# A change to a kernel

A Trainium2 kernel in raw Bass. Each change is traced through the code before it is run; then its result is given, and at the end why.

## The inputs

From the reference program:

~~~python
kernel_name = 'mk_gnn_resnorm_d1_gnn_r64_162c45'
_drawn_inputs = setup_inputs
def setup_inputs(seed: int=0):
    np.random.seed(seed)
    _w = jnp.asarray
    def _rec_inputs():
        import jax
        import jax.numpy as jnp
        _gk = jax.random.key(seed)
        x = -0.0003713 + 1 * jax.random.normal(jax.random.fold_in(_gk, 1), (100000, 128), jnp.float32)
        src = jax.random.randint(jax.random.fold_in(_gk, 2), (50000,), 0, 100000, jnp.int32)
        dst = jax.random.randint(jax.random.fold_in(_gk, 3), (50000,), 0, 100000, jnp.int32)
        _o = jnp.argsort(dst, stable=True)
        src = src[_o]
        dst = dst[_o]
        edge_weight = jax.random.uniform(jax.random.fold_in(_gk, 12), (50000,), jnp.float32, 0.0, 1)
        return (x, src, dst, edge_weight)
    x, src, dst, edge_weight = _rec_inputs()
    def _L0_gnn_setup():
        import jax, jax.numpy as jnp
        import numpy as np
        N = 100000
        E = 12500
        D = 128
        key = jax.random.key(seed)
        ks = jax.random.split(key, 12)
        s = lambda fan_in: 1.0 / np.sqrt(fan_in)
        return {'h': jax.random.normal(ks[0], (N, D), dtype=jnp.float32), 'w': jax.random.uniform(ks[1], (E,), dtype=jnp.float32), 'src': jax.random.randint(ks[2], (E,), 0, N, dtype=jnp.int32), 'dst': jax.random.randint(ks[3], (E,), 0, N, dtype=jnp.int32), 'W1': jax.random.uniform(ks[4], (2 * D + 1, D), jnp.float32, -s(2 * D + 1), s(2 * D + 1)), 'b1': jnp.zeros((D,), jnp.float32), 'W2': jax.random.uniform(ks[5], (D, D), jnp.float32, -s(D), s(D)), 'b2': jnp.zeros((D,), jnp.float32), 'U1': jax.random.uniform(ks[6], (2 * D, D), jnp.float32, -s(2 * D), s(2 * D)), 'c1': jnp.zeros((D,), jnp.float32), 'U2': jax.random.uniform(ks[7], (D, D), jnp.float32, -s(D), s(D)), 'c2': jnp.zeros((D,), jnp.float32)}
    _L0_gnn_all = _L0_gnn_setup()
    _L0_gnn_in = {k: v for k, v in _L0_gnn_all.items() if k in ('W1', 'b1', 'W2', 'b2', 'U1', 'c1', 'U2', 'c2')}
    del _L0_gnn_all
    return {'x': x, 'src': src, 'dst': dst, 'edge_weight': edge_weight, 'L0_gnn_W1': _L0_gnn_in['W1'], 'L0_gnn_b1': _L0_gnn_in['b1'], 'L0_gnn_W2': _L0_gnn_in['W2'], 'L0_gnn_b2': _L0_gnn_in['b2'], 'L0_gnn_U1': _L0_gnn_in['U1'], 'L0_gnn_c1': _L0_gnn_in['c1'], 'L0_gnn_U2': _L0_gnn_in['U2'], 'L0_gnn_c2': _L0_gnn_in['c2']}
def setup_inputs(seed=0):
    import zlib
    import numpy as np
    out = dict(_drawn_inputs(seed))
    spreads = {'L0_gnn_b1': (0.0, 2.0),
     'L0_gnn_b2': (0.0, 0.725),
     'L0_gnn_c1': (0.0, 0.1),
     'L0_gnn_c2': (0.0, 0.1)}
    factors = {'edge_weight': 48.452, 'L0_gnn_W1': 2.964}
    for name, (base, spread) in spreads.items():
        noise = np.random.default_rng([zlib.crc32(name.encode()), seed]).standard_normal(out[name].shape)
        drawn = base * np.exp(spread * noise) if base else spread * noise
        out[name] = jnp.asarray(drawn.astype(out[name].dtype))
    for name, factor in factors.items():
        out[name] = (out[name] * factor).astype(out[name].dtype)
    return out
~~~

## The kernel

This version passes the check below. Parts that the changes do not touch are left out, as marked.

~~~python
import numpy as np
import concourse.bass as bass
from concourse import mybir
from contextlib import ExitStack
P = 128
def build(nc, x, src, dst, edge_weight, W1, b1, W2, b2, U1, c1, U2, c2, out):
    f32, bf16, i32 = mybir.dt.float32, mybir.dt.bfloat16, mybir.dt.int32
    ALU, ACT = mybir.AluOpType, mybir.ActivationFunctionType
    ds = bass.ds
    N, D = x.shape
    E = src.shape[0]
    assert D == P
    EB = 512
    G = EB // P
    STEPS = -(-E // EB)
# ... lines 16 to 24 stand in the diff
    REST = E - FULL * P
    CF = FULL // P
    RF = FULL - CF * P
    SKIP = 1 << 20
    NEG = -3.0e38
    EPS = 1e-5
    with ExitStack() as ctx:
        def sb(name, shape, dt=f32):
            return ctx.enter_context(nc.sbuf_tensor(name, shape, dt))
        def sem(name):
# ... lines 35 to 40 stand in the diff
        b1c, b2c, c1c, c1e, eps = (sb(n, [P, 1]) for n in ("b1c", "b2c", "c1c", "c1e", "eps"))
        ident = sb("ident", [P, P])
        row2 = sb("row2", [1, 2, D])
        part2 = sb("part2", [1, 3, 2, D], bf16)
        c2rep = sb("c2rep", [1, 3, G, D], bf16)
        wc9 = sb("wc9", [P, D], bf16)
        c23 = sb("c23", [P, G * D], bf16)
# ... lines 48 to 66 stand in the diff
        xnT = sb("xnT", [P, 2, EB])
        hn = sb("hn", [P, 2, EB])
        stats = sb("stats", [P, 3, G, 6])
        mv = sb("mv", [P, 3, G, 2])
        std = sb("std", [P, 3, G])
        rstd = sb("rstd", [P, 3, G])
        def bank(name):
            return ctx.enter_context(nc.psum_tensor(name, [P, EB], f32))
        pXs = bank("pXs")
        pXdH = bank("pXdH")
        pMU = bank("pMU")
        pZe = bank("pZe")
        pXn = bank("pXn")
        pHn = bank("pHn")
        pZn = [bank("pZn0"), bank("pZn1")]
        zeroed = sem("zeroed")
        ident_ok = sem("ident_ok")
        weights_in = sem("weights_in")
# ... lines 85 to 90 stand in the diff
        parts_in = sem("parts_in")
        scratch_out = sem("scratch_out")
        tables_T = sem("tables_T")
        b2u_done = sem("b2u_done")
        tables_ok = sem("tables_ok")
        c1e_ok = sem("c1e_ok")
        xn_in = [sem(f"xn_in{k}") for k in range(RING)]
# ... lines 98 to 106 stand in the diff
        e_h2 = sem("e_h2")
        e_z = sem("e_z")
        n_xT = sem("n_xT")
        n_h = sem("n_h")
        n_z = sem("n_z")
# ... lines 112 to 116 left out
        stat_ok = sem("stat_ok")
        var_ok = sem("var_ok")
# ... lines 119 to 272 stand in the diff
                    for j in range(G):
                        last = nc.tensor.transpose(bk[:, j * P:(j + 1) * P], t[:, u, j, :], ident[:, :])
                last.then_inc(e_xT, 1)
            def transpose_nodes(i, u, b):
# ... lines 277 to 280 left out
                for j in range(G):
                    last = nc.tensor.transpose(pXn[:, j * P:(j + 1) * P], xn[:, u, b * G + j, :], ident[:, :])
                last.then_inc(n_xT, 1)
            def message_hidden(i, u):
                step = RING * i + u
                pe.wait_ge(aux_in[u], 32 * (i + 1))
                pe.wait_ge(xsT_ok, step + 1)
                pe.wait_ge(xdT_ok, step + 1)
                nc.tensor.matmul(pXdH[:, :], wc9[:, :], w9[:, u, :], start=True, stop=False)
                nc.tensor.matmul(pXdH[:, :], w1a[:, :], xsT[:, :], start=False, stop=False)
                nc.tensor.matmul(pXdH[:, :], w1b[:, :], xdT[:, :], start=False, stop=True).then_inc(e_h1, 1)
            def messages(i, u):
                pe.wait_ge(h1_ok, RING * i + u + 1)
                nc.tensor.matmul(pMU[:, :], w2[:, :], h1[:, :], start=True, stop=True).then_inc(e_msg, 1)
            def update_hidden(i, u):
                pe.wait_ge(agg_ok, RING * i + u + 1)
                nc.tensor.matmul(pMU[:, :], u1a[:, :], xdT[:, :], start=True, stop=False)
                nc.tensor.matmul(pMU[:, :], u1b[:, :], agg[:, u % 2, :], start=False, stop=True).then_inc(e_h2, 1)
            def updates(bk, hT, done):
                nc.tensor.matmul(bk[:, :], ones[:, :], c23[:, :], start=True, stop=False)
                for j in range(G):
                    last = nc.tensor.matmul(bk[:, j * P:(j + 1) * P], hT[:, j * P:(j + 1) * P], u2[:, :],
                                            start=False, stop=(j == G - 1))
                last.then_inc(done, 1)
            def node_hidden(i, u, b):
                pe.wait_ge(xnT_ok, 2 * (RING * i + u) + b + 1)
                nc.tensor.matmul(pHn[:, :], u1a[:, :], xnT[:, b, :], start=True, stop=True).then_inc(n_h, 1)
            def node_updates(i, u, b, first):
                step = RING * i + u
                pe.wait_ge(hn_ok, 2 * step + b + 1)
                if not first:
                    pe.wait_ge(added, 3 * (step - 1) + b + 1)
                updates(pZn[b], hn[:, b, :], n_z)
            def edge_updates(i, u, first):
                step = RING * i + u
                pe.wait_ge(h2_ok, step + 1)
                if not first:
                    pe.wait_ge(added, 3 * (step - 1) + 3)
                updates(pZe, h2[:, :], e_z)
            def step_of(i, u, first=False, last=False):
                j, v = i + (u + 1) // RING, (u + 1) % RING
                message_hidden(i, u)
                transpose_nodes(i, u, 1)
                node_hidden(i, u, 0)
                messages(i, u)
                node_updates(i, u, 0, first)
                node_hidden(i, u, 1)
                update_hidden(i, u)
                node_updates(i, u, 1, first)
                if not last:
                    transpose_edges(j, v)
                    transpose_nodes(j, v, 0)
                edge_updates(i, u, first)
            pe.wait_ge(c1e_ok, 1)
            pe.wait_ge(parts_in, 16 * 12)
            transpose_edges(0, 0)
# ... lines 337 to 347 stand in the diff
            act.dma_start(row2[0:1, 1, :], c2.rearrange("(a d) -> a d", a=1)).then_inc(rows_in, 16)
            for t, a in ((w1a, W1[0:D, :]), (w1b, W1[D:2 * D, :]), (w2, W2[:, :]), (u1a, U1[0:D, :]),
                         (u1b, U1[D:2 * D, :]), (u2, U2[:, :])):
# ... lines 351 to 360 left out
            cr = "(c r l) -> r c l"
            act.dma_start(mask_d.rearrange(cr, r=P, l=P), maskr[:, :, :]).then_inc(scratch_out, 16)
# ... lines 363 to 396 stand in the diff
                node_relu(i, u, 0)
                node_relu(i, u, 1)
                root(i, u, 0)
                act.wait_ge(e_h2, step + 1)
                nc.scalar.activation(h2[:, :], pMU[:, :], ACT.Relu, bias=c1e[:, :]).then_inc(h2_ok, 1)
# ... lines 402 to 433 stand in the diff
            def link(ins):
# ... lines 435 to 440 stand in the diff
            nc.vector.memset(wc9[:, :], 0.0)
# ... lines 442 to 447 stand in the diff
                for a in range(3):
                    link(nc.vector.tensor_copy(part[:, a], rest))
                    if a < 2:
# ... lines 451 to 462 stand in the diff
            three_parts(wp, wrow[:, :, :])
            dve.wait_ge(chain, links[0])
            dve.nop(nofuse=True)
            dve.sem_inc(scratch_ok, 1)
            dve.wait_ge(rows_in, 32)
            three_parts(part2, row2[:, :, :])
# ... lines 469 to 501 stand in the diff
                for g in range(G):
                    last = nc.vector.bn_stats(stats[:, b, g, :], z[:, g, :])
                last.then_inc(stat_ok, 1)
                dve.wait_ge(stat_ok, batch + 1)
                dve.nop(nofuse=True)
                for g in range(G):
                    last = nc.vector.bn_aggr(mv[:, b, g, :], stats[:, b, g, :])
# ... lines 509 to 515 stand in the diff
                for g in range(G):
# ... lines 517 to 534 stand in the diff
_INS = ['x', 'src', 'dst', 'edge_weight', 'L0_gnn_W1', 'L0_gnn_b1', 'L0_gnn_W2', 'L0_gnn_b2',
        'L0_gnn_U1', 'L0_gnn_c1', 'L0_gnn_U2', 'L0_gnn_c2']
def kernel(**inputs):
# ... lines 538 to 541 left out
    for name in _INS:
        a = np.ascontiguousarray(inputs[name])
        arrays[f"in_{name}_dram"] = a
        args.append(nc.dram_tensor(f"in_{name}_dram", a.shape, mybir.dt.from_np(a.dtype), kind="ExternalInput").ap())
    x = inputs['x']
    args.append(nc.dram_tensor("out_0_dram", x.shape, mybir.dt.float32, kind="ExternalOutput").ap())
# ... lines 548 to 550 left out
~~~

## The check

Each version is built for the chip and then run in the instruction-level simulator with its race detector on. The run must end, and the outputs must be finite and agree with the reference within bounds. A version can fail by a data race, a semaphore race, a deadlock, NaN or inf, wrong values, a read of memory that it has not written, or a refusal by the build. The simulator fills memory that was never written with NaN and refuses most reads of bytes that still belong to an earlier tile.

## Change 1, to the kernel above

~~~diff
--- before.py
+++ after.py
@@ -16,9 +16,13 @@
     NB = 2 * EB
     assert -(-N // NB) == STEPS
     RING = 4
-    ROUNDS = STEPS // RING
-    LEFT = STEPS - ROUNDS * RING
-    assert 1 <= LEFT < RING
+    LONG = 8
+    LAG = LONG - 1
+    AHEAD = 2
+    LEFT = STEPS % LONG
+    ROUNDS = STEPS // LONG
+    PE_ROUNDS = STEPS // RING
+    assert LONG == 2 * RING and 1 <= LEFT < RING
     CH = -(-E // (P * P))
     EP = CH * P * P
     FULL = E // P
@@ -35,6 +39,8 @@
             return ctx.enter_context(nc.semaphore(name))
         mask_d = nc.dram_tensor("mask_d", (EP,), bf16).ap()
         wpart_d = nc.dram_tensor("wpart_d", (9, EP), bf16).ap()
+        src_d, dst_d = (nc.dram_tensor(n, (E, 1), i32).ap() for n in ("src_d", "dst_d"))
+        w_d = nc.dram_tensor("w_d", (E, 1), i32).ap()
         last_d = nc.dram_tensor("last_d", (STEPS, P, G * D), f32).ap()
         w1a, w1b, w2 = sb("w1a", [P, D]), sb("w1b", [P, D]), sb("w2", [P, D])
         u1a, u1b, u2 = sb("u1a", [P, D]), sb("u1b", [P, D]), sb("u2", [P, D])
@@ -48,19 +54,34 @@
         ones = sb("ones", [P, P], bf16)
         ints = sb("ints", [P, 4, CH, P], i32)
         wrow = sb("wrow", [P, CH, P])
-        srcf, dstf, lastf, scf = (sb(n, [P, CH * P]) for n in ("srcf", "dstf", "lastf", "scf"))
+        srcf, dstf, lastf, nowf, latef = (sb(n, [P, CH * P]) for n in ("srcf", "dstf", "lastf", "nowf", "latef"))
+        limit = sb("limit", [P, CH * P], i32)
+        flagp = sb("flagp", [P, 2])
+        ones1 = sb("ones1", [P, 1])
+        flags = sb("flags", [1, 2], i32)
         maskr = sb("maskr", [P, CH, P], bf16)
         wp = sb("wp", [P, 3, CH, P], bf16)
-        src_t, dst_t, sc_t = (sb(n, [P, CH * P], i32) for n in ("src_t", "dst_t", "sc_t"))
+        src_t, dst_t, now_t, late_t = (sb(n, [P, CH * P], i32) for n in ("src_t", "dst_t", "now_t", "late_t"))
+        CW = E // 16
+        assert CW * 16 == E
+        chunk = sb("chunk", [P, CW], i32)
+        chunk_pos = sb("chunk_pos", [P, CW])
+        before = sb("before", [P, CW])
+        place = sb("place", [P, CH * P])
+        place_i = sb("place_i", [P, CH * P], i32)
+        count = sb("count", [P, CH * P])
+        rank = sb("rank", [P, CH * P])
+        moved = sb("moved", [P, 4], i32)
         gi = sb("gi", [P, RING, 2, G], i32)
-        si = sb("si", [P, RING, G], i32)
+        si = sb("si", [P, LONG, G], i32)
+        li = sb("li", [P, RING, G], i32)
         xs = sb("xs", [P, RING, G, D])
         xd = sb("xd", [P, RING, G, D])
         mk = sb("mk", [P, RING, EB], bf16)
         w9 = sb("w9", [P, RING, EB], bf16)
         xn = sb("xn", [P, RING, 2 * G, D])
         on = sb("on", [P, RING, 2 * G, D])
-        oe = sb("oe", [P, RING, G, D])
+        oe = sb("oe", [P, LONG, G, D])
         rs = sb("rs", [P, RING, G, D])
         xsT, xdT, h1, h2 = (sb(n, [P, EB]) for n in ("xsT", "xdT", "h1", "h2"))
         agg = sb("agg", [P, 2, EB])
@@ -85,6 +106,7 @@
         rows_in = sem("rows_in")
         ints_in = sem("ints_in")
         chain = sem("chain")
+        sort_chain = sem("sort_chain")
         indices_ok = sem("indices_ok")
         scratch_ok = sem("scratch_ok")
         parts_ok = sem("parts_ok")
@@ -98,9 +120,10 @@
         aux_in = [sem(f"aux_in{k}") for k in range(RING)]
         gathered = [sem(f"gathered{k}") for k in range(RING)]
         on_out = [sem(f"on_out{k}") for k in range(RING)]
-        oe_out = [sem(f"oe_out{k}") for k in range(RING)]
+        oe_out = [sem(f"oe_out{k}") for k in range(LONG)]
         gi_ok = sem("gi_ok")
         si_ok = sem("si_ok")
+        li_ok = sem("li_ok")
         e_xT = sem("e_xT")
         e_h1 = sem("e_h1")
         e_msg = sem("e_msg")
@@ -119,154 +142,229 @@
         std_ok = sem("std_ok")
         rstd_ok = sem("rstd_ok")
         norm_ok = sem("norm_ok")
+        scattered = [sem(f"scattered{k}") for k in range(LONG)]
         rs_in = [sem(f"rs_in{k}") for k in range(RING)]
-        scattered = [sem(f"scattered{k}") for k in range(RING)]
+        late_out = [sem(f"late_out{k}") for k in range(RING)]
+        iota_ok = sem("iota_ok")
+        flag_in = sem("flag_in")
+        flag_sum = sem("flag_sum")
+        flag_ok = sem("flag_ok")
+        chunk_free = sem("chunk_free")
+        chunk_in = sem("chunk_in")
+        compared = sem("compared")
+        counted = sem("counted")
+        moved_free = sem("moved_free")
+        moved_ok = sem("moved_ok")
+        moved_out = sem("moved_out")
+        sorted_in = sem("sorted_in")
         NW = 10
         block = ctx.enter_context(nc.Block())
         @block.sync
         def _(sp):
+            cr = "(c r l) -> r c l"
+            def load_edges(src, dst, weight, done):
+                for k, (a, off) in enumerate(((src, 0), (dst, 0), (dst, -1), (dst, 1))):
+                    c0 = 1 if off < 0 else 0
+                    sp.dma_start(ints[:, k, c0:CF, :],
+                                 a[c0 * P * P + off:CF * P * P + off].rearrange(cr, r=P, l=P)).then_inc(done, 16)
+                    sp.dma_start(ints[0:RF, k, CF, :],
+                                 a[CF * P * P + off:FULL * P + off].rearrange("(r l) -> r l", l=P)
+                                 ).then_inc(done, 16)
+                    n = REST - 1 if off > 0 else REST
+                    sp.dma_start(ints[RF:RF + 1, k, CF, 0:n],
+                                 a[FULL * P + off:FULL * P + off + n].rearrange("(r l) -> r l", r=1)
+                                 ).then_inc(done, 16)
+                sp.dma_start(ints[1:P, 2, 0, :],
+                             dst[P - 1:P * P - 1].rearrange("(r l) -> r l", l=P)).then_inc(done, 16)
+                sp.dma_start(ints[0:1, 2, 0, 1:P], dst[0:P - 1].rearrange("(r l) -> r l", r=1)).then_inc(done, 16)
+                wr = wrow[:, :, :].bitcast(i32)
+                sp.dma_start(wr[:, 0:CF, :], weight[0:CF * P * P].rearrange(cr, r=P, l=P)).then_inc(done, 16)
+                sp.dma_start(wr[0:RF, CF, :],
+                             weight[CF * P * P:FULL * P].rearrange("(r l) -> r l", l=P)).then_inc(done, 16)
+                sp.dma_start(wr[RF:RF + 1, CF, 0:REST],
+                             weight[FULL * P:E].rearrange("(r l) -> r l", r=1)).then_inc(done, 16)
             sp.wait_ge(zeroed, 1)
-            cr = "(c r l) -> r c l"
-            for k, (a, off) in enumerate(((src, 0), (dst, 0), (dst, -1), (dst, 1))):
-                c0 = 1 if off < 0 else 0
-                sp.dma_start(ints[:, k, c0:CF, :],
-                             a[c0 * P * P + off:CF * P * P + off].rearrange(cr, r=P, l=P)).then_inc(ints_in, 16)
-                sp.dma_start(ints[0:RF, k, CF, :],
-                             a[CF * P * P + off:FULL * P + off].rearrange("(r l) -> r l", l=P)).then_inc(ints_in, 16)
-                n = REST - 1 if off > 0 else REST
-                sp.dma_start(ints[RF:RF + 1, k, CF, 0:n],
-                             a[FULL * P + off:FULL * P + off + n].rearrange("(r l) -> r l", r=1)).then_inc(ints_in, 16)
-            sp.dma_start(ints[1:P, 2, 0, :],
-                         dst[P - 1:P * P - 1].rearrange("(r l) -> r l", l=P)).then_inc(ints_in, 16)
-            sp.dma_start(ints[0:1, 2, 0, 1:P], dst[0:P - 1].rearrange("(r l) -> r l", r=1)).then_inc(ints_in, 16)
-            sp.dma_start(wrow[:, 0:CF, :], edge_weight[0:CF * P * P].rearrange(cr, r=P, l=P)).then_inc(ints_in, 16)
-            sp.dma_start(wrow[0:RF, CF, :],
-                         edge_weight[CF * P * P:FULL * P].rearrange("(r l) -> r l", l=P)).then_inc(ints_in, 16)
-            sp.dma_start(wrow[RF:RF + 1, CF, 0:REST],
-                         edge_weight[FULL * P:E].rearrange("(r l) -> r l", r=1)).then_inc(ints_in, 16)
-            def first_node(i, u):
-                last = isinstance(i, int) and RING * i + u == STEPS - 1
-                return N - NB if last else (RING * i + u) * NB
-            def node_load(i, u, reused):
-                k, step = u, RING * i + u
-                if reused:
+            load_edges(src, dst, edge_weight.bitcast(i32), ints_in)
+            sp.wait_ge(flag_ok, 1)
+            unsorted = sp.value_load(flags[0:1, 0:1])
+            with sp.If(unsorted > 0):
+                with sp.Fori(0, E // CW) as c:
+                    sp.wait_ge(chunk_free, c + 1)
+                    sp.dma_start(chunk[:, :], dst[ds(c * CW, CW)].rearrange("(a e) -> a e", a=1)
+                                 .broadcast_to([P, CW])).then_inc(chunk_in, 16)
+                sp.wait_ge(moved_out, 16 * 3 * CH * P)
+                load_edges(*(t.rearrange("e a -> (e a)") for t in (src_d, dst_d, w_d)), sorted_in)
+            def node_load(i, u):
+                k, step, turn = u % RING, LONG * i + u, 2 * i + u // RING
+                first = step * NB
+                if isinstance(i, int):
+                    first = min(first, N - NB)
+                if not isinstance(i, int) or turn > 0:
                     sp.wait_ge(added, 3 * (step - RING) + 2)
-                sp.dma_start(xn[:, k], x[ds(first_node(i, u), NB), :].rearrange("(p g) d -> p g d", p=P)
+                sp.dma_start(xn[:, k], x[ds(first, NB), :].rearrange("(p g) d -> p g d", p=P)
                              ).then_inc(xn_in[k], 16)
-            def aux_load(i, u, reused):
-                k, step = u, RING * i + u
-                if reused:
+            def aux_load(i, u):
+                k, step, turn = u % RING, LONG * i + u, 2 * i + u // RING
+                if not isinstance(i, int) or turn > 0:
                     sp.wait_ge(agg_ok, step - RING + 1)
                 sp.dma_start(mk[:, k], mask_d[ds(step * EB, EB)].rearrange("(a e) -> a e", a=1)
                              .broadcast_to([P, EB])).then_inc(aux_in[k], 16)
                 sp.dma_start(w9[0:9, k], wpart_d[:, ds(step * EB, EB)]).then_inc(aux_in[k], 16)
             def stores(i, u):
-                k, step = u, RING * i + u
+                k, step = u % RING, LONG * i + u
                 sp.wait_ge(norm_ok, 3 * step + 3)
-                if isinstance(step, int) and step == STEPS - 1:
-                    for j in range(RING):
-                        sp.wait_ge(on_out[j], 16 * (ROUNDS + (j < LEFT - 1)))
-                sp.dma_start(out[ds(first_node(i, u), NB), :].rearrange("(p g) d -> p g d", p=P), on[:, k]
-                             ).then_inc(on_out[k], 16)
+                p0 = (step * NB - (N - NB)) // (2 * G) if isinstance(i, int) and (step + 1) * NB > N else 0
+                sp.dma_start(out[ds(step * NB, NB - p0 * 2 * G), :].rearrange("(p g) d -> p g d", g=2 * G),
+                             on[p0:P, k]).then_inc(on_out[k], 16)
                 sp.dma_start(last_d[ds(step, 1)].rearrange("a p f -> (a p) f"),
-                             oe[:, k].rearrange("p g d -> p (g d)")).then_inc(oe_out[k], 16)
-            node_load(0, 0, False)
-            node_load(0, 1, False)
+                             oe[:, u].rearrange("p g d -> p (g d)")).then_inc(oe_out[u], 16)
+            assert (STEPS * NB - N) % (2 * G) == 0
+            node_load(0, 0)
+            node_load(0, 1)
             sp.wait_ge(scratch_out, 16 * 10)
-            aux_load(0, 0, False)
-            aux_load(0, 1, False)
-            def step_of(i, u, reused):
-                j, v = i + (u + 2) // RING, (u + 2) % RING
-                if not (isinstance(i, int) and RING * j + v >= STEPS):
-                    node_load(j, v, reused)
-                    aux_load(j, v, reused)
+            aux_load(0, 0)
+            aux_load(0, 1)
+            def step_of(i, u):
+                j, v = i + (u + 2) // LONG, (u + 2) % LONG
+                if not isinstance(i, int) or LONG * j + v < STEPS:
+                    node_load(j, v)
+                    aux_load(j, v)
                 stores(i, u)
-            for u in range(RING):
-                step_of(0, u, u + 2 >= RING)
+            for u in range(LONG):
+                step_of(0, u)
             with sp.Fori(1, ROUNDS - 1) as i:
-                for u in range(RING):
-                    step_of(i, u, True)
-            for u in range(RING):
-                step_of(ROUNDS - 1, u, True)
+                for u in range(LONG):
+                    step_of(i, u)
+            for u in range(LONG):
+                step_of(ROUNDS - 1, u)
             for u in range(LEFT):
-                step_of(ROUNDS, u, True)
-            for j in range(RING):
+                step_of(ROUNDS, u)
+            for j in range(LONG):
                 sp.wait_ge(oe_out[j], 16 * (ROUNDS + (j < LEFT)))
-            def row_load(i, u, reused):
-                if reused:
-                    sp.wait_ge(scattered[u], 16 * G * i)
+                sp.wait_ge(scattered[j], 16 * G * (ROUNDS + (j < LEFT)))
+            def row_load(i, u):
+                if not isinstance(i, int) or i > 0:
+                    sp.wait_ge(late_out[u], 16 * G * i)
                 sp.dma_start(rs[:, u].rearrange("p g d -> p (g d)"),
                              last_d[ds(RING * i + u, 1)].rearrange("a p f -> (a p) f")).then_inc(rs_in[u], 16)
-            for u in range(RING):
-                row_load(0, u, False)
-            with sp.Fori(1, ROUNDS) as i:
+            sp.wait_ge(flag_ok, 2)
+            late = sp.value_load(flags[0:1, 1:2])
+            with sp.If(late > 0):
                 for u in range(RING):
-                    row_load(i, u, True)
-            for u in range(LEFT):
-                row_load(ROUNDS, u, True)
-            for j in range(RING):
-                sp.wait_ge(scattered[j], 16 * G * (ROUNDS + (j < LEFT)))
+                    row_load(0, u)
+                with sp.Fori(1, STEPS // RING) as i:
+                    for u in range(RING):
+                        row_load(i, u)
+                for u in range(STEPS % RING):
+                    row_load(STEPS // RING, u)
+                for j in range(RING):
+                    sp.wait_ge(late_out[j], 16 * G * (STEPS // RING + (j < STEPS % RING)))
         @block.gpsimd
         def _(pool):
             pool.memset(ident[:, :], 0.0).then_inc(ident_ok, 1)
             pool.wait_ge(ident_ok, 1)
             pool.affine_select(out=ident[:, :], in_=ident[:, :], compare_op=ALU.not_equal, fill=1.0, base=0,
                                pattern=[[-1, P]], channel_multiplier=1).then_inc(ident_ok, 1)
-            def gathers(i, u, reused):
-                step = RING * i + u
+            for c in range(CH):
+                pool.iota(limit[:, c * P:(c + 1) * P], pattern=[[0, P]],
+                          base=(c * P + 1) * (NB // G) + AHEAD * NB, channel_multiplier=NB // G)
+                pool.iota(place_i[:, c * P:(c + 1) * P], pattern=[[1, P]], base=c * P * P, channel_multiplier=P)
+            pool.iota(chunk[:, :], pattern=[[1, CW]], base=0, channel_multiplier=0).then_inc(iota_ok, 1)
+            pool.wait_ge(flag_ok, 1)
+            unsorted = pool.value_load(flags[0:1, 0:1])
+            with pool.If(unsorted > 0):
+                pool.sem_inc(moved_free, 1)
+                with pool.Fori(0, CH * P) as c:
+                    pool.wait_ge(moved_ok, c + 1)
+                    pool.nop(nofuse=True)
+                    for k, t in ((1, src_d), (2, dst_d), (3, w_d)):
+                        pool.indirect_dma_start(t[:, :], bass.IndirectOffsetOnAxis(ap=moved[:, 0:1], axis=0),
+                                                moved[:, k:k + 1], None, bounds_check=E - 1, oob_is_err=False
+                                                ).then_inc(moved_out, 16)
+                    pool.wait_ge(moved_out, (c + 1) * 48)
+                    pool.nop(nofuse=True)
+                    pool.sem_inc(moved_free, 1)
+            def gathers(i, u):
+                k, step, turn = u % RING, LONG * i + u, 2 * i + u // RING
+                reused = not isinstance(i, int) or turn > 0
                 pool.wait_ge(gi_ok, step + 1)
                 if reused:
                     pool.wait_ge(e_xT, step - RING + 1)
                 pool.nop(nofuse=True)
                 for j in range(G):
-                    pool.indirect_dma_start(xs[:, u, j, :], None, x[:, :],
-                                            bass.IndirectOffsetOnAxis(ap=gi[:, u, 0, j:j + 1], axis=0)
-                                            ).then_inc(gathered[u], 16)
+                    pool.indirect_dma_start(xs[:, k, j, :], None, x[:, :],
+                                            bass.IndirectOffsetOnAxis(ap=gi[:, k, 0, j:j + 1], axis=0)
+                                            ).then_inc(gathered[k], 16)
                 if reused:
                     pool.wait_ge(added, 3 * (step - RING) + 3)
                     pool.nop(nofuse=True)
                 for j in range(G):
-                    pool.indirect_dma_start(xd[:, u, j, :], None, x[:, :],
-                                            bass.IndirectOffsetOnAxis(ap=gi[:, u, 1, j:j + 1], axis=0)
-                                            ).then_inc(gathered[u], 16)
-            for u in range(RING):
-                gathers(0, u, False)
+                    pool.indirect_dma_start(xd[:, k, j, :], None, x[:, :],
+                                            bass.IndirectOffsetOnAxis(ap=gi[:, k, 1, j:j + 1], axis=0)
+                                            ).then_inc(gathered[k], 16)
+            def scatters(i, u):
+                step = LONG * i + u
+                pool.wait_ge(si_ok, step + 1)
+                pool.wait_ge(norm_ok, 3 * step + 3)
+                if not isinstance(i, int) or step + AHEAD < STEPS:
+                    pool.wait_ge(on_out[(u + AHEAD) % RING], 16 * (2 * i + (u + AHEAD) // RING + 1))
+                pool.nop(nofuse=True)
+                for j in range(G):
+                    pool.indirect_dma_start(out[:, :], bass.IndirectOffsetOnAxis(ap=si[:, u, j:j + 1], axis=0),
+                                            oe[:, u, j, :], None, bounds_check=N - 1, oob_is_err=False
+                                            ).then_inc(scattered[u], 16)
+            for u in range(LAG):
+                gathers(0, u)
+            for j in range(AHEAD):
+                pool.wait_ge(on_out[j], 16)
+            gathers(0, LAG)
+            scatters(0, 0)
             with pool.Fori(1, ROUNDS) as i:
-                for u in range(RING):
-                    gathers(i, u, True)
+                for u in range(LONG):
+                    gathers(i, u)
+                    scatters(i - (u < LAG), (u - LAG) % LONG)
             for u in range(LEFT):
-                gathers(ROUNDS, u, True)
-            for j in range(RING):
-                pool.wait_ge(on_out[j], 16 * (ROUNDS + (j < LEFT)))
-            def scatters(i, u):
-                pool.wait_ge(si_ok, RING * i + u + 1)
+                gathers(ROUNDS, u)
+                scatters(ROUNDS - 1, (u - LAG) % LONG)
+            for step in range(STEPS - LAG, STEPS):
+                scatters(step // LONG, step % LONG)
+            for j in range(LONG):
+                pool.wait_ge(scattered[j], 16 * G * (ROUNDS + (j < LEFT)))
+            def late_scatters(i, u):
+                pool.wait_ge(li_ok, RING * i + u + 1)
                 pool.wait_ge(rs_in[u], 16 * (i + 1))
                 pool.nop(nofuse=True)
                 for j in range(G):
-                    pool.indirect_dma_start(out[:, :], bass.IndirectOffsetOnAxis(ap=si[:, u, j:j + 1], axis=0),
+                    pool.indirect_dma_start(out[:, :], bass.IndirectOffsetOnAxis(ap=li[:, u, j:j + 1], axis=0),
                                             rs[:, u, j, :], None, bounds_check=N - 1, oob_is_err=False
-                                            ).then_inc(scattered[u], 16)
-            for u in range(RING):
-                scatters(0, u)
-            with pool.Fori(1, ROUNDS) as i:
-                for u in range(RING):
-                    scatters(i, u)
-            for u in range(LEFT):
-                scatters(ROUNDS, u)
-            for j in range(RING):
-                pool.wait_ge(scattered[j], 16 * G * (ROUNDS + (j < LEFT)))
+                                            ).then_inc(late_out[u], 16)
+            pool.wait_ge(flag_ok, 2)
+            late = pool.value_load(flags[0:1, 1:2])
+            with pool.If(late > 0):
+                with pool.Fori(0, STEPS // RING) as i:
+                    for u in range(RING):
+                        late_scatters(i, u)
+                for u in range(STEPS % RING):
+                    late_scatters(STEPS // RING, u)
+                for j in range(RING):
+                    pool.wait_ge(late_out[j], 16 * G * (STEPS // RING + (j < STEPS % RING)))
         @block.tensor
         def _(pe):
             pe.wait_ge(weights_in, 16 * NW)
             nc.tensor.matmul(pZe[:, 0:1], u1b[:, :], b2c[:, :], start=True, stop=True).then_inc(b2u_done, 1)
+            for k in range(2):
+                pe.wait_ge(flag_in, k + 1)
+                nc.tensor.matmul(pHn[0:1, k:k + 1], flagp[:, k:k + 1], ones1[:, :], start=True, stop=True
+                                 ).then_inc(flag_sum, 1)
             pe.wait_ge(ident_ok, 2)
             pe.wait_ge(indices_ok, 1)
-            for bk, t in ((pXs, srcf), (pXdH, dstf), (pMU, scf)):
+            for bk, t in ((pXs, srcf), (pXdH, dstf), (pMU, nowf), (pXn, latef)):
                 for c in range(CH):
                     nc.tensor.transpose(bk[:, c * P:(c + 1) * P], t[:, c * P:(c + 1) * P], ident[:, :]
                                         ).then_inc(tables_T, 1)
             pe.wait_ge(zeroed, 1)
-            pe.wait_ge(tables_ok, 3)
+            pe.wait_ge(tables_ok, 4)
+            pe.wait_ge(flag_ok, 2)
             def transpose_edges(i, u):
                 pe.wait_ge(gathered[u], 16 * 2 * G * (i + 1))
                 for bk, t in ((pXs, xs), (pXdH, xd)):
@@ -337,11 +435,11 @@
             transpose_nodes(0, 0, 0)
             for u in range(RING):
                 step_of(0, u, first=(u == 0))
-            with pe.Fori(1, ROUNDS) as i:
+            with pe.Fori(1, PE_ROUNDS) as i:
                 for u in range(RING):
                     step_of(i, u)
             for u in range(LEFT):
-                step_of(ROUNDS, u, last=(u == LEFT - 1))
+                step_of(PE_ROUNDS, u, last=(u == LEFT - 1))
         @block.scalar
         def _(act):
             act.dma_start(row2[0:1, 0, :], W1[2 * D:2 * D + 1, :]).then_inc(rows_in, 16)
@@ -363,34 +461,39 @@
             for c in range(3):
                 for a in range(3):
                     act.dma_start(wpart_d[3 * c + a].rearrange(cr, r=P, l=P), wp[:, a]).then_inc(scratch_out, 16)
-            def gather_rows(i, u, reused):
-                if reused:
-                    act.wait_ge(gathered[u], 16 * 2 * G * i)
-                col = (RING * i + u) * G
-                nc.scalar.copy(gi[:, u, 0, :], src_t[:, ds(col, G)])
-                nc.scalar.copy(gi[:, u, 1, :], dst_t[:, ds(col, G)]).then_inc(gi_ok, 1)
-            act.wait_ge(tables_ok, 3)
+            def gather_rows(i, u):
+                k, turn = u % RING, 2 * i + u // RING
+                if not isinstance(i, int) or turn > 0:
+                    act.wait_ge(gathered[k], 16 * 2 * G * turn)
+                col = (LONG * i + u) * G
+                nc.scalar.copy(gi[:, k, 0, :], src_t[:, ds(col, G)])
+                nc.scalar.copy(gi[:, k, 1, :], dst_t[:, ds(col, G)]).then_inc(gi_ok, 1)
+            def scatter_rows(i, u):
+                if not isinstance(i, int) or i > 0:
+                    act.wait_ge(scattered[u], 16 * G * i)
+                nc.scalar.copy(si[:, u, :], now_t[:, ds((LONG * i + u) * G, G)]).then_inc(si_ok, 1)
+            act.wait_ge(tables_ok, 4)
             for u in range(RING):
-                gather_rows(0, u, False)
+                gather_rows(0, u)
             act.wait_ge(c1e_ok, 1)
             act.wait_ge(weights_in, 16 * NW)
             def edge_rows_T(i, u):
-                step = RING * i + u
+                step = LONG * i + u
                 act.wait_ge(e_xT, step + 1)
                 nc.scalar.copy(xsT[:, :], pXs[:, :]).then_inc(xsT_ok, 1)
                 nc.scalar.copy(xdT[:, :], pXdH[:, :]).then_inc(xdT_ok, 1)
             def node_rows_T(i, u, b):
-                act.wait_ge(n_xT, 2 * (RING * i + u) + b + 1)
+                act.wait_ge(n_xT, 2 * (LONG * i + u) + b + 1)
                 nc.scalar.copy(xnT[:, b, :], pXn[:, :]).then_inc(xnT_ok, 1)
             def node_relu(i, u, b):
-                act.wait_ge(n_h, 2 * (RING * i + u) + b + 1)
+                act.wait_ge(n_h, 2 * (LONG * i + u) + b + 1)
                 nc.scalar.activation(hn[:, b, :], pHn[:, :], ACT.Relu, bias=c1c[:, :]).then_inc(hn_ok, 1)
             def root(i, u, b):
-                act.wait_ge(var_ok, 3 * (RING * i + u) + b + 1)
+                act.wait_ge(var_ok, 3 * (LONG * i + u) + b + 1)
                 nc.scalar.activation(std[:, b, :], mv[:, b, :, 1], ACT.Sqrt, bias=eps[:, :]).then_inc(std_ok, 1)
-            def step_of(i, u, last=False, copies=True):
-                step = RING * i + u
-                j, v = i + (u + 1) // RING, (u + 1) % RING
+            def step_of(i, u, last=False):
+                step = LONG * i + u
+                j, v = i + (u + 1) // LONG, (u + 1) % LONG
                 act.wait_ge(e_h1, step + 1)
                 nc.scalar.activation(h1[:, :], pXdH[:, :], ACT.Relu, bias=b1c[:, :]).then_inc(h1_ok, 1)
                 node_rows_T(i, u, 1)
@@ -402,32 +505,36 @@
                 if not last:
                     edge_rows_T(j, v)
                     node_rows_T(j, v, 0)
-                if copies:
-                    gather_rows(i + 1, u, True)
+                scatter_rows(i, u)
+                if not isinstance(i, int) or LONG * i + u + RING < STEPS:
+                    gather_rows(i + (u + RING) // LONG, (u + RING) % LONG)
                 root(i, u, 1)
                 root(i, u, 2)
             edge_rows_T(0, 0)
             node_rows_T(0, 0, 0)
-            for u in range(RING):
+            for u in range(LONG):
                 step_of(0, u)
             with act.Fori(1, ROUNDS - 1) as i:
+                for u in range(LONG):
+                    step_of(i, u)
+            for u in range(LONG):
+                step_of(ROUNDS - 1, u)
+            for u in range(LEFT):
+                step_of(ROUNDS, u, last=(u == LEFT - 1))
+            def late_rows(i, u):
+                if not isinstance(i, int) or i > 0:
+                    act.wait_ge(late_out[u], 16 * G * i)
+                nc.scalar.copy(li[:, u, :], late_t[:, ds((RING * i + u) * G, G)]).then_inc(li_ok, 1)
+            act.wait_ge(flag_ok, 2)
+            late = act.value_load(flags[0:1, 1:2])
+            with act.If(late > 0):
                 for u in range(RING):
-                    step_of(i, u)
-            for u in range(RING):
-                step_of(ROUNDS - 1, u, copies=(u < LEFT))
-            for u in range(LEFT):
-                step_of(ROUNDS, u, last=(u == LEFT - 1), copies=False)
-            def scatter_rows(i, u, reused):
-                if reused:
-                    act.wait_ge(scattered[u], 16 * G * i)
-                nc.scalar.copy(si[:, u, :], sc_t[:, ds((RING * i + u) * G, G)]).then_inc(si_ok, 1)
-            for u in range(RING):
-                scatter_rows(0, u, False)
-            with act.Fori(1, ROUNDS) as i:
-                for u in range(RING):
-                    scatter_rows(i, u, True)
-            for u in range(LEFT):
-                scatter_rows(ROUNDS, u, True)
+                    late_rows(0, u)
+                with act.Fori(1, STEPS // RING) as i:
+                    for u in range(RING):
+                        late_rows(i, u)
+                for u in range(STEPS % RING):
+                    late_rows(STEPS // RING, u)
         @block.vector
         def _(dve):
             links = [0]
@@ -435,6 +542,11 @@
                 links[0] += 1
                 ins.then_inc(chain, 1)
                 dve.wait_ge(chain, links[0])
+            sort_links = [0]
+            def sort_link(ins):
+                sort_links[0] += 1
+                ins.then_inc(sort_chain, 1)
+                dve.wait_ge(sort_chain, sort_links[0])
             nc.vector.memset(ints[:, 0], 0)
             nc.vector.memset(ints[:, 1:4], -1)
             nc.vector.memset(wrow[:, :, :], 0.0)
@@ -442,6 +554,8 @@
             nc.vector.memset(c23[:, :], 0.0)
             nc.vector.memset(w9[:, :, :], 0.0)
             nc.vector.memset(eps[:, :], EPS)
+            nc.vector.memset(ones1[:, :], 1.0)
+            nc.vector.memset(rank[:, :], 0.0)
             nc.vector.memset(ones[:, :], 1.0).then_inc(zeroed, 1)
             dve.wait_ge(zeroed, 1)
             def three_parts(part, rest):
@@ -451,12 +565,68 @@
                         link(nc.vector.tensor_tensor(rest, rest, part[:, a], ALU.subtract))
             dve.wait_ge(ints_in, 16 * 17)
             flat = [ints[:, k].rearrange("r c l -> r (c l)") for k in range(4)]
+            wflat = wrow[:, :, :].rearrange("r c l -> r (c l)")
+            def flag(k, which):
+                link(nc.vector.tensor_reduce(flagp[:, k:k + 1], which, mybir.AxisListType.X, ALU.max))
+                dve.nop(nofuse=True)
+                dve.sem_inc(flag_in, 1)
+                dve.wait_ge(flag_sum, k + 1)
+                nc.vector.tensor_copy(flags[0:1, k:k + 1], pHn[0:1, k:k + 1]).then_inc(flag_ok, 1)
+                dve.wait_ge(flag_ok, k + 1)
+            link(nc.vector.tensor_tensor(lastf[:, :], flat[1], flat[2], ALU.is_lt))
+            flag(0, lastf[:, :])
+            dve.wait_ge(iota_ok, 1)
+            unsorted = dve.value_load(flags[0:1, 0:1])
+            with dve.If(unsorted > 0):
+                UNIT = 2.0 ** -16
+                sort_link(nc.vector.tensor_copy(dstf[:, :], flat[1]))
+                nc.vector.tensor_scalar(place[:, :], place_i[:, :], UNIT, None, ALU.mult)
+                sort_link(nc.vector.tensor_scalar(chunk_pos[:, :], chunk[:, :], UNIT, None, ALU.mult))
+                dve.nop(nofuse=True)
+                dve.sem_inc(chunk_free, 1)
+                with dve.Fori(0, E // CW) as c:
+                    dve.wait_ge(chunk_in, 16 * (c + 1))
+                    dve.nop(nofuse=True)
+                    dve.sem_inc(counted, 1)
+                    with dve.Fori(0, CH * P) as m:
+                        dve.wait_ge(counted, c * (CH * P + 2) + m + 1)
+                        nc.vector.scalar_tensor_tensor(out=before[:, :], in0=chunk[:, :],
+                                                       scalar=dstf[:, ds(m, 1)], in1=chunk_pos[:, :],
+                                                       op0=ALU.subtract, op1=ALU.add).then_inc(compared, 1)
+                        dve.wait_ge(compared, c * (CH * P) + m + 1)
+                        nc.vector.tensor_scalar(before[:, :], before[:, :], place[:, ds(m, 1)], None, ALU.is_lt,
+                                                ALU.add, accum_out=count[:, ds(m, 1)]).then_inc(counted, 1)
+                    dve.wait_ge(counted, (c + 1) * (CH * P + 2) - 1)
+                    nc.vector.tensor_tensor(rank[:, :], rank[:, :], count[:, :], ALU.add)
+                    nc.vector.tensor_scalar(place[:, :], place[:, :], -CW * UNIT, None, ALU.add).then_inc(counted, 1)
+                    dve.wait_ge(counted, (c + 1) * (CH * P + 2))
+                    dve.nop(nofuse=True)
+                    dve.sem_inc(chunk_free, 1)
+                sort_link(nc.vector.tensor_scalar(lastf[:, :], flat[1], 0.0, None, ALU.is_ge))
+                sort_link(nc.vector.scalar_tensor_tensor(out=rank[:, :], in0=rank[:, :], scalar=float(-SKIP),
+                                                         in1=lastf[:, :], op0=ALU.add, op1=ALU.mult))
+                sort_link(nc.vector.tensor_scalar(rank[:, :], rank[:, :], float(SKIP), None, ALU.add))
+                with dve.Fori(0, CH * P) as m:
+                    dve.wait_ge(moved_free, m + 1)
+                    nc.vector.tensor_copy(moved[:, 0:1], rank[:, ds(m, 1)])
+                    nc.vector.tensor_copy(moved[:, 1:2], flat[0][:, ds(m, 1)])
+                    nc.vector.tensor_copy(moved[:, 2:3], flat[1][:, ds(m, 1)])
+                    nc.vector.tensor_copy(moved[:, 3:4].bitcast(f32), wflat[:, ds(m, 1)]).then_inc(moved_ok, 1)
+                dve.wait_ge(sorted_in, 16 * 17)
+                dve.nop(nofuse=True)
             nc.vector.tensor_copy(srcf[:, :], flat[0])
             nc.vector.tensor_scalar(dstf[:, :], flat[1], 0.0, None, ALU.max)
-            link(nc.vector.tensor_tensor(lastf[:, :], flat[1], flat[3], ALU.not_equal))
-            link(nc.vector.scalar_tensor_tensor(out=scf[:, :], in0=flat[1], scalar=float(-SKIP), in1=lastf[:, :],
-                                                op0=ALU.add, op1=ALU.mult))
-            nc.vector.tensor_scalar(scf[:, :], scf[:, :], float(SKIP), None, ALU.add).then_inc(indices_ok, 1)
+            nc.vector.tensor_tensor(lastf[:, :], flat[1], flat[3], ALU.not_equal)
+            link(nc.vector.tensor_tensor(latef[:, :], flat[1], limit[:, :], ALU.is_ge))
+            link(nc.vector.tensor_tensor(latef[:, :], latef[:, :], lastf[:, :], ALU.mult))
+            nc.vector.tensor_tensor(nowf[:, :], lastf[:, :], latef[:, :], ALU.subtract)
+            flag(1, latef[:, :])
+            for t in (nowf, latef):
+                link(nc.vector.scalar_tensor_tensor(out=t[:, :], in0=flat[1], scalar=float(-SKIP), in1=t[:, :],
+                                                    op0=ALU.add, op1=ALU.mult))
+                link(nc.vector.tensor_scalar(t[:, :], t[:, :], float(SKIP), None, ALU.add))
+            dve.nop(nofuse=True)
+            dve.sem_inc(indices_ok, 1)
             link(nc.vector.tensor_tensor(lastf[:, :], flat[1], flat[2], ALU.not_equal))
             link(nc.vector.tensor_scalar(maskr[:, :, :].rearrange("r c l -> r (c l)"), lastf[:, :], NEG, None,
                                          ALU.mult))
@@ -469,33 +639,38 @@
             for g in range(G):
                 last = nc.vector.tensor_copy(c2rep[:, :, g, :], part2[:, :, 1, :])
             last.then_inc(parts_ok, 1)
-            for n, (t, bk) in enumerate(((src_t, pXs), (dst_t, pXdH), (sc_t, pMU))):
+            for n, (t, bk) in enumerate(((src_t, pXs), (dst_t, pXdH), (now_t, pMU), (late_t, pXn))):
                 dve.wait_ge(tables_T, CH * (n + 1))
                 nc.vector.tensor_copy(t[:, :], bk[:, 0:CH * P]).then_inc(tables_ok, 1)
             dve.wait_ge(b2u_done, 1)
             dve.wait_ge(weights_in, 16 * NW)
             nc.vector.tensor_tensor(c1e[:, :], c1e[:, :], pZe[:, 0:1], ALU.add).then_inc(c1e_ok, 1)
             def running_max(i, u, first=False):
-                step = RING * i + u
+                step = LONG * i + u
                 dve.wait_ge(e_msg, step + 1)
                 if not first:
                     dve.wait_ge(agg_ok, step)
-                nc.vector.tensor_tensor_scan(agg[:, u % 2, :], mk[:, u, :], pMU[:, :],
+                nc.vector.tensor_tensor_scan(agg[:, u % 2, :], mk[:, u % RING, :], pMU[:, :],
                                              NEG if first else agg[:, (u + 1) % 2, EB - 1:EB],
                                              ALU.add, ALU.max).then_inc(agg_ok, 1)
             def result(u, b):
+                k = u % RING
                 if b < 2:
-                    return on[:, u, b * G:(b + 1) * G, :], pZn[b], xn[:, u, b * G:(b + 1) * G, :]
-                return oe[:, u], pZe, xd[:, u]
-            def residual(i, u, b, reused):
+                    return on[:, k, b * G:(b + 1) * G, :], pZn[b], xn[:, k, b * G:(b + 1) * G, :]
+                return oe[:, u], pZe, xd[:, k]
+            def residual(i, u, b):
                 z, bk, rows = result(u, b)
-                batch = 3 * (RING * i + u) + b
+                batch = 3 * (LONG * i + u) + b
                 if b < 2:
-                    dve.wait_ge(n_z, 2 * (RING * i + u) + b + 1)
+                    dve.wait_ge(n_z, 2 * (LONG * i + u) + b + 1)
                 else:
-                    dve.wait_ge(e_z, RING * i + u + 1)
-                if reused and b != 1:
-                    dve.wait_ge(on_out[u] if b == 0 else oe_out[u], 16 * i)
+                    dve.wait_ge(e_z, LONG * i + u + 1)
+                turn = 2 * i + u // RING
+                if b == 0 and (not isinstance(i, int) or turn > 0):
+                    dve.wait_ge(on_out[u % RING], 16 * turn)
+                if b == 2 and (not isinstance(i, int) or i > 0):
+                    dve.wait_ge(oe_out[u], 16 * i)
+                    dve.wait_ge(scattered[u], 16 * G * i)
                 nc.vector.tensor_tensor(z, bk[:, :].rearrange("p (g d) -> p g d", g=G), rows, ALU.add
                                         ).then_inc(added, 1)
                 dve.wait_ge(added, batch + 1)
@@ -509,7 +684,7 @@
                 last.then_inc(var_ok, 1)
             def normalise(i, u, b):
                 z, _, _ = result(u, b)
-                batch = 3 * (RING * i + u) + b
+                batch = 3 * (LONG * i + u) + b
                 dve.wait_ge(std_ok, batch + 1)
                 nc.vector.reciprocal(rstd[:, b, :], std[:, b, :]).then_inc(rstd_ok, 1)
                 dve.wait_ge(rstd_ok, batch + 1)
@@ -517,18 +692,18 @@
                     last = nc.vector.tensor_scalar(z[:, g, :], z[:, g, :], mv[:, b, g, 0:1], rstd[:, b, g:g + 1],
                                                    ALU.subtract, ALU.mult)
                 last.then_inc(norm_ok, 1)
-            def step_of(i, u, first=False, reused=True):
+            def step_of(i, u, first=False):
                 running_max(i, u, first)
-                residual(i, u, 0, reused)
-                residual(i, u, 1, reused)
+                residual(i, u, 0)
+                residual(i, u, 1)
                 normalise(i, u, 0)
-                residual(i, u, 2, reused)
+                residual(i, u, 2)
                 normalise(i, u, 1)
                 normalise(i, u, 2)
-            for u in range(RING):
-                step_of(0, u, first=(u == 0), reused=False)
+            for u in range(LONG):
+                step_of(0, u, first=(u == 0))
             with dve.Fori(1, ROUNDS) as i:
-                for u in range(RING):
+                for u in range(LONG):
                     step_of(i, u)
             for u in range(LEFT):
                 step_of(ROUNDS, u)
~~~

### Trace

1. Hunks in order.
- Constants: `LONG = 8`, `LAG = 7`, `AHEAD = 2`, `LEFT = STEPS % LONG`, `ROUNDS`, `PE_ROUNDS`.
- DRAM `src_d`, `dst_d`, `w_d`.
- SBUF: `scf`/`sc_t` become `nowf`, `latef`, `now_t`, `late_t`. New are `limit`, `flagp`, `ones1`, `flags`, `chunk*`, `before`, `place*`, `count`, `rank`, `moved`, `li`. `si` and `oe` grow to 8 slots.
- Semaphores: `oe_out` and `scattered` have 8, `late_out` 4, plus flag and sort semaphores.
- SP: loads as a function, an `If` for unsorted input, loads and stores on `LONG` indexing, a shorter last store, an `If` for late rows.
- Pool: iotas, a branch that moves rows, scatters interleaved with gathers, a late branch.
- PE: two flag matmuls in `pHn`, a fourth table in `pXn`, `PE_ROUNDS`.
- ACT: `scatter_rows` inside the step, a late branch.
- DVE: flags, a rank sort in a branch, now/late split, 8-slot `oe`.

2. Constants. STEPS = 98, NB = 1024, ROUNDS = 12, LEFT = 2, PE_ROUNDS = 24, and 98 % 4 = 2, so the shared `LEFT` also fits PE: 4 + 23*4 + 2 = 98. CH = 4, FULL = 390, CF = 3, RF = 6, REST = 80, CW = 3125, and 3125*16 = 50000.

3. Space. The largest items are chunk, chunk_pos and before (37500 B), xn, on and oe (49152 B), and xs, xd and rs (24576 B). The whole comes to about 194500 B per partition against about 208 KiB. It fits with about 18 KB free. The named semaphores stay under the 256 on the core, of which some are reserved.

4. Is the sort branch taken? `lastf = flat[1] < flat[2]` compares an edge's dst with the previous one. The input is sorted by `argsort(dst)`. Position 0 has previous -1 from the memset. Position 50000 has dst -1 and previous -1, because the previous-load covers only `0:n` with n = 80. No element is true, so flag 0 is 0. The loops on `chunk_free`, `counted`, `moved_free` and `sorted_in` are skipped by all three engines alike. `sort_link` has its own semaphore, so `chain` keeps its static count on either path. The branch must still build: its scalars are [P,1] fp32, its indirect offsets are int32, and `w_d` is int32 through bitcasts, so no DMA casts. `accum_out` with `op1=ALU.add` is the least familiar form, but no operand breaks a rule.

5. Flag handshake. DVE reduces into `flagp[:, k:k+1]` under `link`, increments `flag_in`, PE multiplies by `ones1` into `pHn[0:1, k:k+1]`, and DVE reads it after `flag_sum`. The second matmul waits for `flag_in` 2, which follows DVE's wait on `flag_ok` 1, hence after the first PSUM read, so the bank never has PE and DVE at once. Node work in `pHn` follows `pe.wait_ge(flag_ok, 2)`. `ones1` is written before `zeroed`. Could PE sit at `weights_in` while ACT needs DVE? The weight DMAs stand ahead of the scratch writes on ACT, but lines 351 to 360 are left out; nothing printed makes a cycle. The register loads all follow `flag_ok`, and word 1 is not word 0.

6. Tables. `limit` comes from Pool before `iota_ok`, which DVE waits for. Pool's cores each run in order, so the last iota's completion covers the earlier ones. `latef` is linked before `nowf` reads it, and both in-place updates follow `flag(1, ...)`. `indices_ok` is incremented after the last linked write. PE sends four tables to pXs, pXdH, pMU and pXn; DVE copies at `tables_T` 4, 8, 12, 16; PE and ACT wait for `tables_ok` 4. Each 512-column table fills one bank.

7. Are there late rows? With q = c*128 + r, `limit` = 256(q+1) + 2048. Sorted dst at edge e lies near 2e, so the tile's end is near 256(q+1). The fluctuation over 50000 draws is a few hundred nodes, below 2048. The late flag is expected to be 0. If it were not, Pool's late branch waits for `rs_in` and `li_ok` and starts after every early scatter has finished.

8. Last store. Step 97: first = min(99328, 98976) = 98976, p0 = 352/8 = 44. The store puts `on[44:128]`, 84 partitions of 8 rows, into 672 rows from 99328, ending at 100000. Row 44*8 of the loaded block is node 99328. It no longer overlaps step 96, so the dropped waits had guarded nothing else.

9. Can a scatter meet a node store? Scatter s carries q up to 4s+3, so its dst is below 256(4s+4) + 2048 = 1024(s+3). It waits for the on-store of s+2: u = 2, i = 0 gives `on_out[0]` at 32, the store of step 4. Stores 0 and 1 are waited for before `gathers(0, LAG)`; scatter 0 waits for 2, scatter 1 for 3, and so on to scatter 95 for 97. Later stores begin at 1024(s+3). Bytes are disjoint and every earlier store is complete. Only one `on_out[k]` DMA is in flight, because `residual` b = 0 waits for 16*turn before `on` is refilled. Two scatters never write one row, as only a run's last edge keeps its index. Would a detector compare whole tensors for `out[:, :]`? The Trainium skill does not say; the actual bytes do not meet.

10. Scatter indices. The loop's i = 1, u = 0 gives `scatters(0, 1)`; u = 7 gives `scatters(1, 0)`. At i = 11, u = 7 it is 88. The tail gives 89, 90, then 91 to 97. Each is done once and in order, so `si_ok >= step + 1` matches ACT's order. Final counts of `scattered` are 64*13 for j < 2 and 64*12 for the rest.

11. Slot reuse. DVE refills `oe[:, u]` after `oe_out[u]` at 16*i and `scattered[u]` at 64*i, so both readers have finished. ACT rewrites `si[:, u]` after the same 64*i. For `gi`, step s+4 has turn = s//4 + 1: at s = 8, k = 0, turn = 3 and the wait is 384, the gathers of steps 0, 4 and 8. DVE uses `u % RING` for mk, xn, on and xd, agreeing with SP and Pool.

12. Deadlock over LAG? DVE at step s needs scatter s-8, which stands on Pool after `gathers(s-1)`. That gather needs gi from ACT's step s-5, `e_xT` of s-5 and `added` of s-5. The scatter needs the norm of s-8, the store of s-6 and si of s-8. All lie behind s. For s = 8: Pool does gathers 0 to 6, waits for stores 0 and 1, gathers 7, then scatter 0 waits for store 2, which needs nothing from step 8. ACT's `scatter_rows` at s = 8 needs only scatter 0. No cycle.

13. SP loads. Step 4 is loaded in step 2's turn after `added` 2; the steady loop ends at i = 10 and reaches at most step 89; the tail guard stops at 98. Order is kept.

14. Weighing. The riskiest access is the early scatter into `out` beside the node stores. It is closed by the `on_out[(u + AHEAD) % RING]` wait together with the `limit` split. What remains is how indirect writes are judged and whether the unused sort branch builds. The forecast is a pass.

Verdict before the run: it passes the check (chance of passing: 80 in 100).

### Result

The version passed the check.

## Why change 1 passed

A near version deadlocked:

~~~text
DeadlockException: Deadlock detected!
simulate(): machine quiescent with 12 timeline(s) still parked — deadlock:
  Core 0: DVE waits for an instruction of its own.
  The program has branches, so an instruction said to be still to come may never run.
  Core 0: DVE is stuck at I-3541 (TensorTensor, kernel.py:615): chain (Sem105) is 3 and must be >= 8. DVE I-3541 (TensorTensor, kernel.py:615) would add 1, but DVE is stuck at it; 17 more instructions would add to it.
[cut]
~~~

From that version to this one:

~~~diff
--- before.py
+++ after.py
@@ -107,4 +107,5 @@
         ints_in = sem("ints_in")
         chain = sem("chain")
+        sort_chain = sem("sort_chain")
         indices_ok = sem("indices_ok")
         scratch_ok = sem("scratch_ok")
@@ -542,4 +543,9 @@
                 ins.then_inc(chain, 1)
                 dve.wait_ge(chain, links[0])
+            sort_links = [0]
+            def sort_link(ins):
+                sort_links[0] += 1
+                ins.then_inc(sort_chain, 1)
+                dve.wait_ge(sort_chain, sort_links[0])
             nc.vector.memset(ints[:, 0], 0)
             nc.vector.memset(ints[:, 1:4], -1)
@@ -574,7 +580,7 @@
             with dve.If(unsorted > 0):
                 UNIT = 2.0 ** -16
-                link(nc.vector.tensor_copy(dstf[:, :], flat[1]))
+                sort_link(nc.vector.tensor_copy(dstf[:, :], flat[1]))
                 nc.vector.tensor_scalar(place[:, :], place_i[:, :], UNIT, None, ALU.mult)
-                link(nc.vector.tensor_scalar(chunk_pos[:, :], chunk[:, :], UNIT, None, ALU.mult))
+                sort_link(nc.vector.tensor_scalar(chunk_pos[:, :], chunk[:, :], UNIT, None, ALU.mult))
                 dve.nop(nofuse=True)
                 dve.sem_inc(chunk_free, 1)
@@ -597,8 +603,8 @@
                     dve.nop(nofuse=True)
                     dve.sem_inc(chunk_free, 1)
-                link(nc.vector.tensor_scalar(lastf[:, :], flat[1], 0.0, None, ALU.is_ge))
-                link(nc.vector.scalar_tensor_tensor(out=rank[:, :], in0=rank[:, :], scalar=float(-SKIP),
-                                                    in1=lastf[:, :], op0=ALU.add, op1=ALU.mult))
-                link(nc.vector.tensor_scalar(rank[:, :], rank[:, :], float(SKIP), None, ALU.add))
+                sort_link(nc.vector.tensor_scalar(lastf[:, :], flat[1], 0.0, None, ALU.is_ge))
+                sort_link(nc.vector.scalar_tensor_tensor(out=rank[:, :], in0=rank[:, :], scalar=float(-SKIP),
+                                                         in1=lastf[:, :], op0=ALU.add, op1=ALU.mult))
+                sort_link(nc.vector.tensor_scalar(rank[:, :], rank[:, :], float(SKIP), None, ALU.add))
                 with dve.Fori(0, CH * P) as m:
                     dve.wait_ge(moved_free, m + 1)
~~~

The easiest break is DVE's running count of `chain`. `link` adds one to the Python number `links[0]` while the program is built, whether or not the chip later enters `dve.If(unsorted > 0)`. The edges arrive sorted by dst, so the flag is 0 and the branch is skipped.

In the near version its five `link` calls raised `links[0]` by 5 but never incremented the semaphore.

Counted out: the `ALU.is_lt` compare and the reduce in `flag(0, ...)` bring `chain` to 2. The five skipped links carry the built count to 7. The `ALU.is_ge` compare into `latef` adds one, so `chain` is really 3 and the built wait is 8. This is the message: "chain (Sem105) is 3 and must be >= 8", with DVE stuck at the next TensorTensor, which would itself add 1.

Here `sort_link` keeps `sort_links[0]` and `sort_chain` for the branch alone. Every wait on `sort_chain` is inside the same `If`, and every `chain` increment on DVE is outside it, so built and real counts agree on either path. The rule comes from the code and the message: increments in a branch not taken do not happen, yet the build-time counter includes them. The taken path was not run.

The trace in hindsight. The forecast was right. Step 4 decided it: the flag is 0, and "`chain` keeps its static count on either path" because `sort_link` has its own semaphore. Its closing step ranked the early scatter beside the node stores as riskiest, not this count. The result settles the doubt about whole-tensor judging of `out[:, :]`, and shows that the unused sort branch builds. Step 5 left the weight loads open because their lines are left out. Step 7 rested on an estimate of the spread of dst. The sort and its `accum_out` form were not run.

To carry over. When linked instructions move under a runtime `If`, check that every semaphore whose wait values come from a build-time counter is incremented equally on both paths, or that the branch has a counter and semaphore of its own.
